# MetaFormer block: relative-position token mixing, gated projection, feed-forward network and residuals

A Trainium2 kernel in raw Bass, and a series of changes to it. Each change is traced through the code, then its result is given.

`rel_mlp` computes the relative-position kernel into `a_dram`, and `values` normalizes `x` and writes the SiLU of its `Wv` projection to `v_dram`. `convolve` multiplies `v` chunks by Toeplitz tiles `T` read back from `a_dram` and stores `y_dram`. `groups` then takes up to four token tiles per step, forms the gate `u`, multiplies it by `y`, projects into `acc`, and runs the feed-forward part of the preceding group in the same step. Each engine has its own instruction stream, and weights and activations are split into high and low parts for most of the matmuls. Counting semaphores order producers, consumers and buffer reuse; the sync engine issues nearly all loads, and the activation engine stores `v`.

## The inputs

The reference program's inputs, by name, type and shape:

~~~text
x: float32 [64, 14, 14, 512]
L0_conv_Wu: float32 [512, 1024]
L0_conv_bu: float32 [1024]
L0_conv_Wv: float32 [512, 1024]
L0_conv_bv: float32 [1024]
L0_conv_Wo: float32 [1024, 512]
L0_conv_bo: float32 [512]
L0_conv_rpe_pos_w: float32 [2, 512]
L0_conv_rpe_pos_b: float32 [512]
L0_conv_rpe_w1: float32 [512, 512]
L0_conv_rpe_b1: float32 [512]
L0_conv_rpe_w2: float32 [512, 512]
L0_conv_rpe_b2: float32 [512]
L0_conv_rpe_w3: float32 [512, 512]
L0_conv_rpe_b3: float32 [512]
L0_conv_rpe_out_w: float32 [512, 1024]
L0_conv_rpe_out_b: float32 [1024]
L0_ffn_fc1_w: float32 [2048, 512]
L0_ffn_fc1_b: float32 [2048]
L0_ffn_fc2_w: float32 [256, 2048]
L0_ffn_fc2_b: float32 [256]
~~~

## The kernel

This version passes the check below. Parts that the changes do not touch are left out, as marked.

~~~python
from contextlib import ExitStack
import numpy as np
import concourse.bass as bass
from concourse import mybir
F32 = mybir.dt.float32
F32R = mybir.dt.float32r
U32 = mybir.dt.uint32
ALU = mybir.AluOpType
ACT = mybir.ActivationFunctionType
P = 128
IMAGES, SIDE = 64, 14
POS = SIDE * SIDE
HALF = POS // 2
ROWS_HALF = SIDE // 2
TOKENS = IMAGES * POS
TILES = TOKENS // P
E = 512
EC = E // P
D = 1024
DC = D // P
HID = 2048
HC = HID // P
LL = E // 2
LC = LL // P
REL = 2 * SIDE - 1
NREL = REL * REL
W_REL = -(-NREL // 4) * 4
OT = -(-NREL // P)
CC = 16
CHUNKS = D // CC
VC = P
V_PIECES = 4
FIRST_PIECES = (0, 20, 40, 58, IMAGES)
MORE_PIECES = tuple(range(0, IMAGES + 1, IMAGES // V_PIECES))
TROWS = ROWS_HALF + SIDE
GT = 4
GROUPS = -(-TILES // GT)
# ... lines 38 to 40 left out
def rel_mlp(nc, d, env):
    L = 4
    HW = W_REL // 2
    PIECE = 2048
    W1_BANKS = LC * HID // 512
    with ExitStack() as ctx:
        sb = lambda n, s, t=F32: ctx.enter_context(nc.sbuf_tensor(n, s, t))
        sem = lambda n: ctx.enter_context(nc.semaphore(n))
# ... lines 49 to 55 left out
        H = [[sb(f"mlp_h{p}{i}", [P, EC, OT * P], F32R) for p in ("hi", "lo")] for i in range(2)]
        relu_sq = sb("mlp_relu_sq", [P, 2, 2, W_REL])
        relu, sq = relu_sq[:, 0], relu_sq[:, 1]
        T = sb("mlp_T", [P, OT * P])
        R = sb("mlp_R", [1, W_REL])
# ... lines 61 to 64 left out
        banks = [ctx.enter_context(nc.psum_tensor(f"mlp_ps{i}", [P, 512], F32)) for i in range(8)]
# ... lines 66 to 83 left out
        SPLIT_AT = {(0, 1): 0, (1, 1): 1, (2, 0): 2, (2, 1): 3, (2, 3): 4}
# ... lines 85 to 89 left out
        def _(sp):
            sp.dma_start(pos[:], d["rel_pos"]).then_inc(pos_loaded, 16)
            sp.dma_start(pos_w[0:2, :], d["L0_conv_rpe_pos_w"]).then_inc(pos_loaded, 16)
            sp.dma_start(pos_w[2:3, :], d["L0_conv_rpe_pos_b"].unsqueeze(0)).then_inc(pos_loaded, 16)
            for i in range(len(pieces)):
                sp.dma_start(stage[i], pieces[i][0]).then_inc(staged[i], 16)
                if i < L - 1:
                    sp.dma_start(bias[:, i, :], d[f"L0_conv_rpe_b{i + 1}"].unsqueeze(0)).then_inc(bias_loaded, 16)
            sp.dma_start(gamma[:], d["rel_gamma"]).then_inc(small_loaded, 16)
            b = d["L0_conv_rpe_out_b"]
            sp.dma_start(bout[:], bass.AP(b.tensor, 0, [[0, P], [1, D]])).then_inc(small_loaded, 16)
            sp.dma_start(interp[:], d["half_interpT"].rearrange("(k p) n -> p k n", p=P)).then_inc(small_loaded, 16)
            sp.dma_start(fc1[1], rows("fc1_wT")[:, 1, :]).then_inc(fc1_loaded[1], 16)
            sp.dma_start(env.wv_stage, rows("L0_conv_Wv")).then_inc(wv_staged, 16)
            sp.dma_start(env.ident[:], d["ident"]).then_inc(wv_staged, 16)
            for i in range(2):
                sp.dma_start(env.xA[i][:], d["x"][i * P:(i + 1) * P, :]).then_inc(env.xA_loaded[i], 16)
            sp.wait_ge(lo_ready, EC * L)
            sp.wait_ge(added, EC * L)
            sp.dma_start(fc1[0], rows("fc1_wT")[:, 0, :]).then_inc(fc1_loaded[0], 16)
            for t in range(OT):
                sp.wait_ge(a_ready, 2 * (t + 1))
                n = min(P, NREL - t * P)
                dst = bass.AP(env.a_dram.tensor, t * P * CC, [[CC, n], [NREL * CC, CHUNKS], [1, CC]])
                sp.dma_start(dst, env.a_tile[0:n, t, :].rearrange("p (k c) -> p k c", c=CC)).then_inc(env.a_stored, 16)
            for k in range(2, EC):
                sp.wait_ge(fc1_used, k - 1)
                sp.dma_start(fc1[k % 2], rows("fc1_wT")[:, k, :]).then_inc(fc1_loaded[k % 2], 16)
            for i in range(W1_BANKS):
                sp.wait_ge(w1_out[i % 2], i // 2 + 1)
                r, n = i // (HID // 512), i % (HID // 512)
                sp.dma_start(env.w1_dram[r * P:(r + 1) * P, n * 512:(n + 1) * 512], env.w1_tile[:, i, :]).then_inc(env.w1_stored, 16)
# ... lines 122 to 197 left out
        def _(act):
# ... lines 199 to 233 left out
            act.wait_ge(wv_staged, 32)
            act.wait_ge(a_prod, 2 * OT)
            nc.scalar.copy(env.wv[0][:], env.wv_stage).then_inc(wv_hi, 1)
            for i in range(1, W1_BANKS, 2):
# ... lines 238 to 240 left out
        def _(pool):
            for n, i in enumerate(SPLIT_AT.values()):
                pool.wait_ge(w_hi, n + 1)
                nc.gpsimd.tensor_tensor(pieces[i][2], stage[i], pieces[i][1].bitcast(F32), ALU.subtract).then_inc(w_lo, 1)
        @block.vector
        def _(dve):
            nc.vector.memset(ones[:], 1.0).then_inc(ones_set, 1)
            nc.vector.memset(T[:], E / P).then_inc(T_set, 1)
            for part in H[0] + H[1]:
                nc.vector.memset(part[:, :, W_REL:].bitcast(U32), 0)
            dve.wait_ge(T_set, 1)
            for l in range(L):
                for m in range(EC):
                    use = EC * l + m
                    dve.wait_ge(relu_ready, 2 * (use + 1))
                    nc.vector.tensor_tensor(H[l % 2][1][:, m, 0:W_REL], relu[:, use % 2], H[l % 2][0][:, m, 0:W_REL].bitcast(F32),
                                            ALU.subtract).then_inc(lo_ready, 1)
                    dve.wait_ge(squared, use + 1)
                    if m == 0 and l:
                        dve.wait_ge(summed, 2 * l)
                    elif m:
                        dve.wait_ge(added, use)
                    nc.vector.scalar_tensor_tensor(out=T[:, 0:W_REL], in0=T[:, 0:W_REL], scalar=RMS_EPS if m == 0 else 1.0,
                                                   in1=sq[:, use % 2], op0=ALU.mult, op1=ALU.add).then_inc(added, 1)
            dve.wait_ge(col_rooted, 1)
            nc.vector.reciprocal(cinv[:], crms[:]).then_inc(col_inverted, 1)
            dve.wait_ge(col_inverted, 1)
            dve.wait_ge(small_loaded, 48)
            nc.vector.tensor_tensor(coef[:], cinv[:], gamma[:], ALU.mult).then_inc(coef_ready, 1)
            dve.wait_ge(coef_ready, 1)
            for t in range(OT):
                dve.wait_ge(gb_ready, t + 1)
                for n in range(2):
                    dve.wait_ge(a_prod, 2 * t + n + 1)
                    a = env.a_tile[:, t, n * 512:(n + 1) * 512]
                    nc.vector.scalar_tensor_tensor(out=a, in0=banks[2 * (t % 3) + n][:], scalar=coef[:, t:t + 1],
                                                   in1=a, op0=ALU.mult, op1=ALU.add).then_inc(a_ready, 1)
            dve.wait_ge(wv_hi, 1)
            nc.vector.tensor_tensor(env.wv[1][:], env.wv_stage, env.wv[0][:].bitcast(F32), ALU.subtract)
            for i in range(0, W1_BANKS, 2):
                dve.wait_ge(w1_prod, i + 1)
                nc.vector.tensor_copy(env.w1_tile[:, i, :], banks[i][:]).then_inc(w1_out[0], 1)
def values(nc, d, env):
    with ExitStack() as ctx:
        sb = lambda n, s, t=F32: ctx.enter_context(nc.sbuf_tensor(n, s, t))
        sem = lambda n: ctx.enter_context(nc.semaphore(n))
# ... lines 287 to 293 left out
        xtl = [sb(f"xtlA{i}", [P, E], F32R) for i in range(2)]
        v = [sb(f"vA{i}", [P, D]) for i in range(2)]
        stat = [sb(f"statA{i}", [P, 6]) for i in range(2)]
        mv = [sb(f"mvA{i}", [P, 2]) for i in range(2)]
        var = [sb(f"varA{i}", [P, 1]) for i in range(2)]
        rstd = [sb(f"rstdA{i}", [P, 1]) for i in range(2)]
        psT = [ctx.enter_context(nc.psum_tensor(f"psTA{i}", [P, E], F32)) for i in range(2)]
        psV = [[ctx.enter_context(nc.psum_tensor(f"psVA{i}{n}", [P, 512], F32)) for n in range(2)] for i in range(2)]
        b_loaded, const_set = sem("bv_loaded"), sem("constA")
        WU_AFTER = 4
        WU_PARTS = EC
        wu_stage = env.x.rearrange("p i c -> p (i c)").rearrange("p (k n) -> p k n", n=D)
        wu_staged, wu_hi, wu_lo = sem("wu_staged"), sem("wu_hi_done"), sem("wu_lo_done")
        v_stored = [sem(f"vA_stored{i}") for i in range(2)]
        chain, mean_ready, var_ready, rstd_ready = sem("chainA"), sem("meanA"), sem("varA"), sem("rstdA")
        normed, turned, hi_ready, lo_ready = sem("normedA"), sem("turnedA"), sem("hiA"), sem("loA")
        v_prod, v_pre, v_act = sem("v_prod"), sem("v_pre"), sem("v_act")
        block = ctx.enter_context(nc.Block())
        PAIRS = TILES // 2
        def tiles_of(piece):
            return -(-FIRST_PIECES[piece + 1] * POS // P)
        def before_pair(piece):
            return min((tiles_of(piece) + 6) // 2, PAIRS)
        def first_pair(step):
            for s in range(2):
                step(0, s, True)
        def more_pairs(eng, step, lo, hi):
            with eng.Fori(lo, hi) as j:
                for s in range(2):
                    step(j, s, False)
        @block.sync
        def _(sp):
            def load(j, s, first):
                sp.wait_ge(normed, 2 * j + s - 1)
                sp.dma_start(x[s][:], d["x"][bass.ds((2 * j + s) * P, P), :]).then_inc(x_loaded[s], 16)
            def first_v(piece):
                stored = tiles_of(piece)
                for s in range(2):
                    sp.wait_ge(v_stored[s], 16 * ((stored + 1 - s) // 2))
                load_v(sp, nc, env, 0, 0, piece, FIRST_PIECES)
            b = d["L0_conv_bv"]
            sp.dma_start(bvb[:], bass.AP(b.tensor, 0, [[0, P], [1, D]])).then_inc(b_loaded, 16)
            def first_wu(half):
                if half:
                    sp.wait_ge(wu_lo, WU_PARTS // 2)
                src = d["L0_conv_Wu"].rearrange("(k p) n -> p k n", p=P)[:, half * EC // 2:(half + 1) * EC // 2, :]
                sp.dma_start(wu_stage, src).then_inc(wu_staged, 16)
            def first_x():
                sp.wait_ge(wu_lo, WU_PARTS)
                sp.dma_start(in_pairs(env.x, GT), token_pairs(d["x"], 0, GT)).then_inc(env.x_loaded, 16)
            sp.wait_ge(env.a_stored, 16 * OT)
            sp.wait_ge(env.w1_stored, 16 * LC * HID // 512)
            done = 1
            for i in range(2):
                at = before_pair(i)
                more_pairs(sp, load, done, at)
                first_v(i)
                more_pairs(sp, load, at, at + 2)
                load_T(sp, nc, env, i, i)
                more_pairs(sp, load, at + 2, at + WU_AFTER)
                first_wu(i)
                done = at + WU_AFTER
            more_pairs(sp, load, done, done + 6)
            first_x()
            more_pairs(sp, load, done + 6, before_pair(2))
            first_v(2)
            more_pairs(sp, load, before_pair(2), PAIRS)
            first_v(3)
        @block.gpsimd
        def _(pool):
            nc.gpsimd.memset(minus_half[:], -0.5).then_inc(const_set, 1)
            pool.wait_ge(const_set, 1)
            def root(j, s, first):
                pool.wait_ge(var_ready, 2 * j + s + 1)
                if not first:
                    pool.wait_ge(normed, 2 * j + s - 1)
                nc.gpsimd.tensor_tensor(rstd[s][:], var[s][:], minus_half[:], ALU.pow).then_inc(rstd_ready, 1)
            first_pair(root)
            done = 1
            for i in range(WU_PARTS):
                upto = before_pair(2 * i // WU_PARTS) + WU_AFTER + 1 + 2 * (i % (WU_PARTS // 2))
                more_pairs(pool, root, done, upto)
                done = upto
                pool.wait_ge(wu_staged, 16 * (2 * i // WU_PARTS + 1))
                k = slice(i * EC // WU_PARTS, (i + 1) * EC // WU_PARTS)
                staged = wu_stage[:, i % (WU_PARTS // 2), :].unsqueeze(1)
                nc.gpsimd.tensor_copy(env.wu[0][:, k, :], staged).then_inc(wu_hi, 1)
                root(upto, 0, False)
                pool.wait_ge(wu_hi, i + 1)
                nc.gpsimd.tensor_tensor(env.wu[1][:, k, :], staged, env.wu[0][:, k, :].bitcast(F32), ALU.subtract).then_inc(wu_lo, 1)
                root(upto, 1, False)
                done = upto + 1
            more_pairs(pool, root, done, PAIRS)
        @block.vector
        def _(dve):
            def norm(j, s, first):
                t = 2 * j + s
                dve.wait_ge(x_loaded[s], 16 * (j + 1) if not first else 16)
                nc.vector.bn_stats(stat[s][:], x[s][:]).then_inc(chain, 1)
                dve.wait_ge(chain, t + 1)
# ... lines 394 to 434 left out
        def _(pe):
            def turn(j, s, first):
                t = 2 * j + s
                pe.wait_ge(normed, t + 1)
                if not first:
                    pe.wait_ge(lo_ready, t - 1)
                for k in range(EC):
                    mm = nc.tensor.transpose(psT[s][:, k * P:(k + 1) * P], xn[s][:, k * P:(k + 1) * P], ident[:])
                mm.then_inc(turned, 1)
            def project(j, s, first):
                t = 2 * j + s
                pe.wait_ge(lo_ready, t + 1)
                if not first:
                    pe.wait_ge(v_pre, 2 * (t - 1))
                parts = [(xth[s], wvh), (xth[s], wvl), (xtl[s], wvh)]
                for n in range(2):
                    for k in range(EC):
                        for i, (a, b) in enumerate(parts):
                            mm = nc.tensor.matmul(psV[s][n][:], a[:, k * P:(k + 1) * P], b[:, k, n * 512:(n + 1) * 512],
                                                  start=(k == 0 and i == 0), stop=(k == EC - 1 and i == 2))
                mm.then_inc(v_prod, 1)
            turn(0, 0, True)
            turn(0, 1, True)
            project(0, 0, True)
            turn(1, 0, False)
            project(0, 1, True)
            turn(1, 1, False)
            with pe.Fori(1, PAIRS - 1) as j:
                for s in range(2):
                    project(j, s, False)
                    turn(j + 1, s, False)
            for s in range(2):
                project(PAIRS - 1, s, False)
        @block.scalar
        def _(act):
            def high(j, s, first):
                t = 2 * j + s
                act.wait_ge(turned, t + 1)
                if not first:
                    act.wait_ge(v_prod, t - 1)
                nc.scalar.copy(xth[s][:], psT[s][:]).then_inc(hi_ready, 1)
            def silu(j, s, first):
                t = 2 * j + s
                act.wait_ge(v_pre, 2 * (t + 1))
                nc.scalar.activation(v[s][:], v[s][:], ACT.Silu).then_inc(v_act, 1)
                act.wait_ge(v_act, t + 1)
                act.dma_start(env.v_dram[bass.ds(t * P, P), :], v[s][:]).then_inc(v_stored[s], 16)
            high(0, 0, True)
            high(0, 1, True)
            with act.Fori(1, PAIRS) as j:
                for s in range(2):
                    high(j, s, False)
                    silu(j - 1, s, False)
            for s in range(2):
                silu(PAIRS - 1, s, False)
            for s in range(2):
                act.wait_ge(v_stored[s], 16 * PAIRS)
def load_v(sp, nc, env, j, s, piece, bounds=MORE_PIECES):
    b0, b1 = bounds[piece:piece + 2]
    for kh in range(2):
        src = env.v_dram.rearrange("(b q) c -> q b c", q=POS)[
            kh * HALF:(kh + 1) * HALF, b0:b1, bass.ds((2 * j + s) * VC, VC)]
        sp.dma_start(env.v[s][:, kh, b0:b1, :], src).then_inc(env.v_loaded[s], 16)
def load_T(sp, nc, env, n, par):
    for p in range(ROWS_HALF):
        src = env.a_rows[bass.ds(n, 1), p]
        sp.dma_start(env.T[par][p * SIDE:(p + 1) * SIDE].rearrange("q (r s) c -> q r (s c)", r=TROWS),
                     src.rearrange("o q r f -> (o q) r f")).then_inc(env.T_loaded[par], 16)
def token_pairs(rows, g, nt):
    return rows[bass.ds(g * GT * P, nt * P), :].rearrange("(t p e) c -> p t (e c)", p=P, e=2)
def in_pairs(t, nt):
    return t[:, 0:nt, :].rearrange("p (t e) c -> p t (e c)", e=2)
def convolve(nc, d, env):
    VCH = D // VC
    TPV = VC // CC
    HQ = CC // 2
    BANKS = HQ // 2
    EARLY = 2
    with ExitStack() as ctx:
        sb = lambda n, s, t=F32: ctx.enter_context(nc.sbuf_tensor(n, s, t))
        sem = lambda n: ctx.enter_context(nc.semaphore(n))
        env.v.append(sb("vB1", [HALF, 2, IMAGES, VC]))
        v, T, v_loaded, T_loaded = env.v, env.T, env.v_loaded, env.T_loaded
        y = [sb(f"yB{i}", [P, HQ, POS]) for i in range(2)]
        ps = [ctx.enter_context(nc.psum_tensor(f"psB{i}", [P, 512], F32)) for i in range(2 * BANKS)]
        y_stored = [sem(f"yB_stored{i}") for i in range(2)]
        bank_ready, out_dve, out_act = sem("bank_ready"), sem("y_out_dve"), sem("y_out_act")
        block = ctx.enter_context(nc.Block())
        @block.sync
        def _(sp):
            def store_y(n, par):
                for h in range(2):
                    dst = env.y_dram.rearrange("(n h q) (b p) -> n h b q p", h=2, q=HQ, p=POS)[bass.ds(n, 1), h]
                    sp.dma_start(dst.rearrange("o b q p -> (o b) q p"), y[par][h * IMAGES:(h + 1) * IMAGES]).then_inc(y_stored[par], 16)
            def chunk(j, s, tt, first, last):
                n = 2 * TPV * j + TPV * s + tt
                if not (first and n < 2):
                    sp.wait_ge(bank_ready, BANKS * (n - 1))
                    load_T(sp, nc, env, n, tt % 2)
                if 2 <= tt < 2 + V_PIECES:
                    if s == 0:
                        if not (first and tt - 2 < EARLY):
                            load_v(sp, nc, env, j, 1, tt - 2)
                    elif not last:
                        load_v(sp, nc, env, j + 1, 0, tt - 2)
                if not (first and n < 2):
                    sp.wait_ge(out_dve, BANKS // 2 * (n - 1))
                    sp.wait_ge(out_act, BANKS // 2 * (n - 1))
                    store_y(n - 2, tt % 2)
            for piece in range(EARLY):
                load_v(sp, nc, env, 0, 1, piece)
            for s in range(2):
                for tt in range(TPV):
                    chunk(0, s, tt, True, False)
            with sp.Fori(1, VCH // 2 - 1) as j:
                for s in range(2):
                    for tt in range(TPV):
                        chunk(j, s, tt, False, False)
            for s in range(2):
                for tt in range(TPV):
# ... lines 555 to 562 left out
        def _(pe):
            def chunk(j, s, tt, first):
                n = 2 * TPV * j + TPV * s + tt
                par = tt % 2
                if tt == 0:
                    pe.wait_ge(v_loaded[s], 2 * V_PIECES * 16 * (j + 1))
                pe.wait_ge(T_loaded[par], ROWS_HALF * 16 * (TPV * j + TPV // 2 * s + tt // 2 + 1))
                for h in range(2):
                    for qq in range(BANKS):
                        bank = ps[par * BANKS + qq]
                        if h == 0 and not (first and n < 2):
                            pe.wait_ge(out_dve if qq % 2 == 0 else out_act, BANKS // 2 * (n - 2) + qq // 2 + 1)
                        for q in (2 * qq, 2 * qq + 1):
                            for kh in range(2):
                                c = h * HQ + q
                                mm = nc.tensor.matmul(bank[h * IMAGES:(h + 1) * IMAGES, (q % 2) * POS:(q % 2 + 1) * POS],
                                                      v[s][:, kh, :, tt * CC + c],
                                                      T[par][:, kh * HALF:kh * HALF + POS, c],
                                                      start=(kh == 0), stop=(kh == 1))
                        if h == 1:
                            mm.then_inc(bank_ready, 1)
            for s in range(2):
                for tt in range(TPV):
                    chunk(0, s, tt, True)
            with pe.Fori(1, VCH // 2) as j:
                for s in range(2):
                    for tt in range(TPV):
                        chunk(j, s, tt, False)
        def evacuate(eng, copy, done, odd):
            def chunk(j, s, tt, first):
                n = 2 * TPV * j + TPV * s + tt
# ... lines 594 to 596 left out
                for qq in range(odd, BANKS, 2):
                    eng.wait_ge(bank_ready, BANKS * n + qq + 1)
                    copy(y[par][:, 2 * qq:2 * qq + 2, ::-1],
                         ps[par * BANKS + qq][:, 0:2 * POS].rearrange("p (q n) -> p q n", q=2)).then_inc(done, 1)
            for s in range(2):
                for tt in range(TPV):
# ... lines 603 to 608 left out
        def _(dve):
            evacuate(dve, nc.vector.tensor_copy, out_dve, 0)
        @block.scalar
        def _(act):
            evacuate(act, nc.scalar.copy, out_act, 1)
def groups(nc, d, env):
    G = GT * P
    GP = G // 2
    YR, HR = 4, 3
    with ExitStack() as ctx:
        sb = lambda n, s, t=F32: ctx.enter_context(nc.sbuf_tensor(n, s, t))
        psum = lambda n: ctx.enter_context(nc.psum_tensor(n, [P, 512], F32))
        sem = lambda n: ctx.enter_context(nc.semaphore(n))
        ident, x, x_loaded = env.ident, env.x, env.x_loaded
        bu, b1 = sb("bu", [P, DC]), sb("b1", [P, HC])
        bo, b2 = sb("bo", [P, E]), sb("b2", [P, LL])
        minus_half = sb("minus_half", [P, GT])
        step_in, half_col, warm = sb("step_in", [P, 1]), sb("half_col", [P, 1]), sb("warm", [P, 2])
        xn, x1, r = (sb(n, [P, GT, E]) for n in ("xn", "x1", "r"))
# ... lines 628 to 660 left out
        CONSTS = 4
# ... lines 662 to 664 left out
            for i in range(2):
                k = slice(i * src.shape[1] // 2, (i + 1) * src.shape[1] // 2)
                pieces.append((src[:, k, :], hi[:, k, :], lo[:, k, :]))
        WO = 2
        def stage(i):
            k = pieces[i][0].shape[1]
            return (x1, r)[i % 2].rearrange("p i c -> p (i c)").rearrange("p (k n) -> p k n", k=k)
        def tiles(g):
            return max(0, min(GT, TILES - GT * g)) if g >= 0 else 0
        def iterations(eng, step):
            for g in range(3):
                step(g, tiles(g), tiles(g - 1), tiles(g - 2), tiles(g + 1), g)
            with eng.Fori(3, GROUPS - 2) as g:
                step(g, GT, GT, GT, GT, 3)
            for g in range(GROUPS - 2, GROUPS + 2):
                step(g, tiles(g), tiles(g - 1), tiles(g - 2), tiles(g + 1), 3)
        @block.sync
        def _(sp):
            def load_constants():
                for t, name in ((bu, "bu"), (b1, "b1")):
                    sp.dma_start(t[:], d[name]).then_inc(const_loaded, 16)
                for t, name, n in ((bo, "L0_conv_bo", E), (b2, "L0_ffn_fc2_b", LL)):
                    sp.dma_start(t[:], bass.AP(d[name].tensor, 0, [[0, P], [1, n]])).then_inc(const_loaded, 16)
            def load_x(g, nt):
                sp.dma_start(in_pairs(x, nt), token_pairs(x_rows, g, nt)).then_inc(x_loaded, 16)
            def load_y(g, m, nt):
                sp.dma_start(y[:, m % YR, 0:nt * P], env.y_dram[m * P:(m + 1) * P, bass.ds(g * G, nt * P)]).then_inc(y_loaded[m % YR], 16)
            for i, (src, _, _) in enumerate(pieces):
                if i == WO:
                    load_constants()
                    for m in range(YR):
                        load_y(0, m, GT)
                if i >= 2:
                    sp.wait_ge(w_lo, i - 1)
                sp.dma_start(stage(i), src).then_inc(staged[i % 2], 16)
            def step(g, cur, prev, last, nxt, age):
                if last:
                    sp.wait_ge(out_ready, GT // 2 * (g - 2) + last // 2)
                    sp.dma_start(token_pairs(out_rows, g - 2, last), in_pairs(r, last)).then_inc(out_stored, 16)
                if cur:
                    for m in range(YR, DC):
                        sp.wait_ge(z_made, DC * g + m - YR + 1)
                        load_y(g, m, cur)
                if nxt:
                    sp.wait_ge(bo_added, GT * g + cur)
                    load_x(g + 1, nxt)
                    for m in range(YR):
                        sp.wait_ge(z_made, DC * g + m + YR + 1)
                        load_y(g + 1, m, nxt)
            iterations(sp, step)
            sp.wait_ge(out_stored, 16 * GROUPS)
        @block.gpsimd
        def _(pool):
            nc.gpsimd.memset(minus_half[:], -0.5).then_inc(half_set, 1)
            pool.wait_ge(half_set, 1)
            def first_norm(g, nt):
                pool.wait_ge(var1_ready, g + 1)
                nc.gpsimd.tensor_tensor(rstd1[:, 0:nt], var1[:, 0:nt], minus_half[:, 0:nt], ALU.pow).then_inc(rstd1_ready, 1)
            first_norm(0, GT)
            pool.wait_ge(const_loaded, 16 * CONSTS)
            def step(g, cur, prev, last, nxt, age):
                if prev:
                    pool.wait_ge(var2_ready, g)
                    nc.gpsimd.tensor_tensor(rstd2[:, 0:prev], var2[:, 0:prev], minus_half[:, 0:prev], ALU.pow).then_inc(rstd2_ready, 1)
                for i in range(GT):
                    if i % 2 and i < prev:
                        pool.wait_ge(s_ready, GT * (g - 1) + i + 1)
                        if age >= 2:
                            pool.wait_ge(rest_ready, g - 1)
                        nc.gpsimd.tensor_tensor(s4[:, i // 2, :], s[:, i - 1, :], s[:, i, :], ALU.add).then_inc(s4_ready, 1)
                    if i < cur:
                        if i == 0:
                            pool.wait_ge(xn_ready, GT * g + cur)
                            if age == 0:
                                pool.wait_ge(w_lo, len(pieces) - 1)
                        if prev:
                            pool.wait_ge(r_ready, GT * (g - 1) + i + 1)
                        nc.gpsimd.tensor_tensor(x1[:, i, :], x[:, i, :], bo[:], ALU.add).then_inc(bo_added, 1)
                if nxt:
                    first_norm(g + 1, nxt)
            iterations(pool, step)
        @block.tensor
        def _(pe):
            def turn(g, i, age):
                pe.wait_ge(xn_ready, GT * g + i + 1)
                if age:
# ... lines 751 to 758 left out
            def step(g, cur, prev, last, nxt, age):
                n, pairs = cur * P, prev * P // 2
                def make_u(m):
                    if m == 0:
                        pe.wait_ge(xtl_ready, GT * g + cur)
                    if m >= 2:
                        pe.wait_ge(u_ready, DC * g + m - 1)
                    elif age >= 2:
                        pe.wait_ge(h_act, 2 * HC * (g - 1))
                    for k in range(EC):
                        c = slice(m * P, (m + 1) * P)
# ... lines 770 to 772 left out
                def make_ll():
                    pe.wait_ge(s4_ready, GT // 2 * (g - 1) + prev // 2)
                    if age >= 2:
                        pe.wait_ge(lln_ready, g - 1)
# ... lines 777 to 781 left out
                def use_z(q):
                    if age == 0 and q == 0:
                        pe.wait_ge(w_lo, WO)
                    pe.wait_ge(zl_ready, DC * g + q + 1)
                    for i in range(cur):
                        t = slice(i * P, (i + 1) * P)
# ... lines 788 to 792 left out
                def make_h(m):
# ... lines 794 to 797 left out
                    if m >= 2:
                        pe.wait_ge(h_act, 2 * (HC * (g - 1) + m - 1))
                    elif cur:
                        pe.wait_ge(u_ready, DC * g + DC - 1 + m)
                    else:
                        pe.wait_ge(h_act, 2 * HC * (g - 1))
                    for k in range(LC):
                        c = slice(m * P, (m + 1) * P)
# ... lines 806 to 808 left out
                def use_h(q):
                    pe.wait_ge(hl_ready, HC * (g - 1) + q + 1)
                    for t in range(prev // 2):
                        c = slice(t * P, (t + 1) * P)
                        mm = three(ffn[t][:, 0:LL], [h[:, q % HR, c] for h in (hh, hl)], [w[:, q, :] for w in env.w2],
                                   q == 0, q == HC - 1)
                    mm.then_inc(h_used, 1)
                for m in range(DC):
                    if cur:
                        make_u(m)
                    if prev and m == DC - 1:
                        make_ll()
                    if cur and m >= 1:
                        use_z(m - 1)
                if prev:
                    make_h(0)
                    make_h(1)
                if cur:
                    use_z(DC - 1)
                for m in range(2, HC):
# ... lines 829 to 840 left out
        def _(act):
# ... lines 842 to 853 left out
            def high_ll(g, pairs):
                act.wait_ge(ll_prod, g)
                nc.scalar.copy(llh[:, :, 0:pairs], ffn[1][:].rearrange("p (c t) -> p c t", c=LC)[:, :, 0:pairs]).then_inc(llh_ready, 1)
            def step(g, cur, prev, last, nxt, age):
                n, pairs = cur * P, prev * P // 2
                if cur:
                    for m in range(DC):
                        act.wait_ge(u_prod, DC * g + m + 1)
                        if age or m >= 2:
                            act.wait_ge(zl_ready, DC * g + m - 1)
                        nc.scalar.activation(u[:, m % 2, 0:n], work[m % 2][:, 0:n], ACT.Silu, bias=bu[:, m:m + 1]).then_inc(u_ready, 1)
                        if age == 0 and WO + m < len(pieces):
# ... lines 866 to 869 left out
                for m in range(HC):
                    if m >= HC - GT and m - (HC - GT) < nxt:
                        high(g + 1, m - (HC - GT))
                    if prev:
                        act.wait_ge(h_prod, HC * (g - 1) + m + 1)
                        if age >= 2 or m >= 2:
                            act.wait_ge(hl_ready, HC * (g - 1) + m - 1)
                        if age >= 2 or m >= HR:
                            act.wait_ge(h_used, HC * (g - 1) + m - HR + 1)
                        for dst in (hf[:, m % 2, 0:pairs], hh[:, m % HR, 0:pairs]):
                            nc.scalar.activation(dst, work[m % 2][:, 0:pairs], ACT.Gelu, bias=b1[:, m:m + 1]).then_inc(h_act, 1)
# ... lines 881 to 884 left out
        def _(dve):
            def statistics(g, lo, hi, src, stat, done):
                for i in range(lo, hi):
                    nc.vector.bn_stats(stat[:, i, :], src[:, i, :]).then_inc(done, 1)
            def variances(g, nt, stat, stats, mv, means, var, eps, done):
                dve.wait_ge(stats, GT * g + nt)
                nc.vector.memset(step_in[:], 0.0)
                for i in range(nt):
                    nc.vector.bn_aggr(mv[:, i, :], stat[:, i, :]).then_inc(means, 1)
                dve.wait_ge(means, GT * g + nt)
                nc.vector.tensor_scalar(var[:, 0:nt], mv[:, 0:nt, 1], eps, None, ALU.add).then_inc(done, 1)
            def norm(i):
                nc.vector.tensor_scalar(xn[:, i, :], x[:, i, :], mv1[:, i, 0:1], rstd1[:, i:i + 1],
                                        ALU.subtract, ALU.mult).then_inc(xn_ready, 1)
            def low(g, i):
                dve.wait_ge(xth_ready, GT * g + i + 1)
                t = slice(i * P, (i + 1) * P)
                nc.vector.tensor_tensor(xtl[:, :, t], acc[i][:].rearrange("p (k t) -> p k t", k=EC),
                                        xth[:, :, t].bitcast(F32), ALU.subtract).then_inc(xtl_ready, 1)
            def second_norm(g, i, age):
                if age >= 2 and i == 0:
                    dve.wait_ge(s4_ready, GT // 2 * g)
# ... lines 907 to 916 left out
                nc.vector.tensor_tensor(r[:, i, :], r[:, i, :], x1[:, i, :], ALU.add).then_inc(r_ready, 1)
            dve.wait_ge(x_loaded, 16)
            statistics(0, 0, GT, x, stat1, stats1)
            variances(0, GT, stat1, stats1, mv1, means1, var1, LN1_EPS, var1_ready)
# ... lines 921 to 923 left out
            def split_low(i):
                dve.wait_ge(w_hi, i + 1)
                nc.vector.tensor_tensor(pieces[i][2], stage(i), pieces[i][1].bitcast(F32), ALU.subtract).then_inc(w_lo, 1)
# ... lines 927 to 933 left out
            dve.wait_ge(b2_halved, 1)
            def next_norm(g, nt, stage):
                if stage in (0, 1):
                    if stage == 0:
                        dve.wait_ge(x_loaded, 16 * (g + 1))
                    statistics(g, 2 * stage, min(2 * stage + 2, nt), x, stat1, stats1)
                elif stage == 2:
                    variances(g, nt, stat1, stats1, mv1, means1, var1, LN1_EPS, var1_ready)
                else:
                    if stage == 3:
                        dve.wait_ge(rstd1_ready, g + 1)
                        dve.wait_ge(turned, GT * g)
                    for i in range(2 * (stage - 3), min(2 * (stage - 3) + 2, nt)):
                        norm(i)
            def first_sum(g, i):
                dve.wait_ge(acc_ready, GT * g + i + 1)
                dve.wait_ge(bo_added, GT * g + i + 1)
                nc.vector.tensor_tensor(x1[:, i, :], acc[i][:], x1[:, i, :], ALU.add).then_inc(x1_ready, 1)
            NORM_AT = (4, 5, 6, 8, 9)
            FIRST_NORM_AT = {6: (0, 1), 7: (2, 3, 4)}
            def add_sum(g, t):
                blocks = r[:, 2 * t:2 * t + 2, :].rearrange("p e (c w) -> p e c w", w=2)
                add = lln[:, t, :].unsqueeze(1).unsqueeze(3).broadcast_to([P, 2, LL, 2])
                nc.vector.tensor_tensor(blocks, blocks, add, ALU.add).then_inc(out_ready, 1)
            def step(g, cur, prev, last, nxt, age):
                n, pairs = cur * P, prev * P // 2
                for m in range(DC):
                    if m < last // 2:
                        if m == 0:
# ... lines 963 to 965 left out
                    if cur:
                        dve.wait_ge(u_ready, DC * g + m + 1)
                        dve.wait_ge(y_loaded[m % YR], 16 * (DC // YR * g + m // YR + 1))
                        z = u[:, m % 2, 0:n]
                        nc.vector.tensor_tensor(z.rearrange("c (t e p) -> c t e p", e=2, p=P), z.rearrange("c (t e p) -> c t e p", e=2, p=P),
                                                y[:, m % YR, 0:n].rearrange("c (t p e) -> c t e p", e=2, p=P), ALU.mult).then_inc(z_made, 1)
                        dve.wait_ge(z_made, DC * g + m + 1)
                        if m >= 2:
                            dve.wait_ge(wo_used, (DC - 1) * g + m - 1)
                        elif age:
                            dve.wait_ge(acc_ready, GT * g)
                        nc.vector.tensor_copy(zh[:, m % 2, 0:n], z).then_inc(zh_ready, 1)
                        dve.wait_ge(zh_ready, DC * g + m + 1)
                        nc.vector.tensor_tensor(zl[:, m % 2, 0:n], z, zh[:, m % 2, 0:n].bitcast(F32), ALU.subtract).then_inc(zl_ready, 1)
                        if age == 0 and WO + m < len(pieces):
                            split_low(WO + m)
                        if age == 0 and m in FIRST_NORM_AT:
                            for stage_of_norm in FIRST_NORM_AT[m]:
                                next_norm(g + 1, nxt, stage_of_norm)
                    if prev:
                        if 0 < m < 3:
                            dve.wait_ge(x1_ready, GT * (g - 1) + prev)
                            statistics(g - 1, 2 * m - 2, min(2 * m, prev), x1, stat2, stats2)
                            if m == 2:
                                variances(g - 1, prev, stat2, stats2, mv2, means2, var2, LN2_EPS, var2_ready)
                        elif 3 <= m < 3 + prev:
                            second_norm(g - 1, m - 3, age)
                        if m == DC - 1:
# ... lines 994 to 1002 left out
                for m in range(HC):
                    if prev:
                        dve.wait_ge(h_act, 2 * (HC * (g - 1) + m + 1))
                        if age >= 2 or m >= HR:
                            dve.wait_ge(h_used, HC * (g - 1) + m - HR + 1)
                        nc.vector.tensor_tensor(hl[:, m % HR, 0:pairs], hf[:, m % 2, 0:pairs], hh[:, m % HR, 0:pairs].bitcast(F32),
                                                ALU.subtract).then_inc(hl_ready, 1)
                    if m < cur:
                        first_sum(g, m)
                    if nxt and age and m in NORM_AT:
                        next_norm(g + 1, nxt, NORM_AT.index(m))
                    if m >= HC - GT and m - (HC - GT) < nxt:
                        low(g + 1, m - (HC - GT))
                if prev:
                    dve.wait_ge(h_used, HC * g)
                    dve.wait_ge(rest_ready, g)
                    for t in range(prev // 2):
                        ins = nc.vector.scalar_tensor_tensor(out=lln[:, t, :], in0=ffn[t][:, 0:LL], scalar=0.5, in1=lln[:, t, :],
                                                             op0=ALU.mult, op1=ALU.add)
                    ins.then_inc(lln_ready, 1)
            iterations(dve, step)
def metaformer(nc, d):
    env = Env()
    env.a_dram = nc.dram_tensor("rel_kernel", [CHUNKS, NREL, CC], F32).ap()
    env.v_dram = nc.dram_tensor("v_scratch", [TOKENS, D], F32).ap()
    env.y_dram = nc.dram_tensor("y_scratch", [D, TOKENS], F32).ap()
    env.a_rows = bass.AP(env.a_dram.tensor, 0, [[NREL * CC, CHUNKS], [REL * CC, ROWS_HALF], [CC, SIDE], [REL * CC, TROWS], [1, SIDE * CC]])
    env.w1_dram = nc.dram_tensor("w1_scratch", [LL, HID], F32).ap()
    with ExitStack() as ctx:
        sem = lambda n: ctx.enter_context(nc.semaphore(n))
# ... lines 1033 to 1036 left out
        parts = lambda n, s, **side: [ctx.enter_context(nc.sbuf_tensor(f"{n}_{part}", s, F32R, **side)) for part in ("hi", "lo")]
        env.ident = ctx.enter_context(nc.sbuf_tensor("ident", [P, P], F32, side="right"))
        with ExitStack() as first:
            shared = env.shared = first.enter_context(nc.sbuf_tensor("v_chunk0", [P, 2 * IMAGES * VC], F32))
# ... lines 1041 to 1046 left out
            with ExitStack() as second:
                env.wv = [second.enter_context(nc.sbuf_tensor(n, [P, EC, D], F32R)) for n in ("wv_hi", "wv_lo")]
                env.xA = [second.enter_context(nc.sbuf_tensor(f"xA{i}", [P, E], F32)) for i in range(2)]
                rel_mlp(nc, d, env)
                env.x = ctx.enter_context(nc.sbuf_tensor("x", [P, GT, E], F32, side="right"))
                env.wu = parts("wu", [P, EC, D], side="right")
                env.T = [first.enter_context(nc.sbuf_tensor(f"T{i}", [HALF, TROWS * SIDE, CC], F32, side="right")) for i in range(2)]
# ... lines 1054 to 1077 left out
def kernel(**inputs):
# ... lines 1079 to 1089 left out
    d = {n: nc.dram_tensor("in_" + n, a.shape, mybir.dt.from_np(a.dtype), kind="ExternalInput").ap() for n, a in arrays.items()}
    d["out"] = nc.dram_tensor("out", (TOKENS, E), F32, kind="ExternalOutput").ap()
# ... lines 1092 to 1095 left out
~~~

## The check

Each version is built for the chip and then run in the instruction-level simulator with its race detector on. The run must end, and the outputs must be finite and agree with the reference within bounds. A version can fail by a data race (a PSUM bank conflict among them), a semaphore race, a deadlock, NaN or inf, wrong values, a read of memory that it has not written, or a refusal by the build. The simulator fills memory that was never written with NaN and refuses most reads of bytes that still belong to an earlier tile.

## Change 1, to the kernel above

~~~diff
--- before.py
+++ after.py
@@ -509,7 +509,6 @@
     TPV = VC // CC
     HQ = CC // 2
     BANKS = HQ // 2
-    EARLY = 2
     with ExitStack() as ctx:
         sb = lambda n, s, t=F32: ctx.enter_context(nc.sbuf_tensor(n, s, t))
         sem = lambda n: ctx.enter_context(nc.semaphore(n))
@@ -533,16 +532,13 @@
                     load_T(sp, nc, env, n, tt % 2)
                 if 2 <= tt < 2 + V_PIECES:
                     if s == 0:
-                        if not (first and tt - 2 < EARLY):
-                            load_v(sp, nc, env, j, 1, tt - 2)
+                        load_v(sp, nc, env, j, 1, tt - 2)
                     elif not last:
                         load_v(sp, nc, env, j + 1, 0, tt - 2)
                 if not (first and n < 2):
                     sp.wait_ge(out_dve, BANKS // 2 * (n - 1))
                     sp.wait_ge(out_act, BANKS // 2 * (n - 1))
                     store_y(n - 2, tt % 2)
-            for piece in range(EARLY):
-                load_v(sp, nc, env, 0, 1, piece)
             for s in range(2):
                 for tt in range(TPV):
                     chunk(0, s, tt, True, False)
@@ -706,11 +702,11 @@
                         sp.wait_ge(z_made, DC * g + m - YR + 1)
                         load_y(g, m, cur)
                 if nxt:
-                    sp.wait_ge(bo_added, GT * g + cur)
-                    load_x(g + 1, nxt)
                     for m in range(YR):
                         sp.wait_ge(z_made, DC * g + m + YR + 1)
                         load_y(g + 1, m, nxt)
+                    sp.wait_ge(bo_added, GT * g + cur)
+                    load_x(g + 1, nxt)
             iterations(sp, step)
             sp.wait_ge(out_stored, 16 * GROUPS)
         @block.gpsimd
@@ -950,7 +946,6 @@
                 dve.wait_ge(bo_added, GT * g + i + 1)
                 nc.vector.tensor_tensor(x1[:, i, :], acc[i][:], x1[:, i, :], ALU.add).then_inc(x1_ready, 1)
             NORM_AT = (4, 5, 6, 8, 9)
-            FIRST_NORM_AT = {6: (0, 1), 7: (2, 3, 4)}
             def add_sum(g, t):
                 blocks = r[:, 2 * t:2 * t + 2, :].rearrange("p e (c w) -> p e c w", w=2)
                 add = lln[:, t, :].unsqueeze(1).unsqueeze(3).broadcast_to([P, 2, LL, 2])
@@ -979,9 +974,6 @@
                         nc.vector.tensor_tensor(zl[:, m % 2, 0:n], z, zh[:, m % 2, 0:n].bitcast(F32), ALU.subtract).then_inc(zl_ready, 1)
                         if age == 0 and WO + m < len(pieces):
                             split_low(WO + m)
-                        if age == 0 and m in FIRST_NORM_AT:
-                            for stage_of_norm in FIRST_NORM_AT[m]:
-                                next_norm(g + 1, nxt, stage_of_norm)
                     if prev:
                         if 0 < m < 3:
                             dve.wait_ge(x1_ready, GT * (g - 1) + prev)
@@ -1009,7 +1001,7 @@
                                                 ALU.subtract).then_inc(hl_ready, 1)
                     if m < cur:
                         first_sum(g, m)
-                    if nxt and age and m in NORM_AT:
+                    if nxt and m in NORM_AT:
                         next_norm(g + 1, nxt, NORM_AT.index(m))
                     if m >= HC - GT and m - (HC - GT) < nxt:
                         low(g + 1, m - (HC - GT))
~~~

The change drops the early `load_v` calls for the second `v` buffer, issues `load_x` after the next group's `load_y` calls, and moves the first group's `next_norm` stages into the `HC` loop. Two things are to be checked: whether `load_x(g + 1, nxt)` can issue before the vector engine must pass its `x_loaded` wait, and whether `v_loaded[1]` reaches the count that `convolve`'s `chunk` awaits.

In step `g` the sync engine waits `z_made` up to `DC * g + 8`, then `bo_added`, then issues `load_x(g + 1, nxt)`. The vector engine raises `z_made` eight times in its `DC` loop. Stage 0 of `next_norm`, which waits `x_loaded`, now runs for every `g` that has a next group in the `HC` loop at `m` = 4, the first entry of `NORM_AT`. The pool adds behind `bo_added` need `xn_ready` for group `g`, `r_ready` from `second_norm` in the `DC` loop, and in step 0 `w_lo` from `split_low` in that loop. The pool's waits ahead of and between those adds, `var2_ready` and `s_ready`, come from that loop too, and `rest_ready` at `g - 1` is one that the vector engine has itself awaited at the end of step `g - 1`. None of these needs the new `x`, so the load issues ahead of the wait it serves.

`TPV` is 8 and `V_PIECES` is 4. With `s == 0` in round 0, `tt` = 2 to 5 issues four `load_v` calls of two DMAs each, and 8 times 16 gives the 128 awaited at `tt == 0` of `chunk(0, 1, 0, True)`. The last call stands behind `bank_ready` 16, raised by chunks 0 to 3. Those read `v[0]`, filled by `first_v`, so the second buffer's loads need nothing from itself.

Verdict: it passes the check.

Result: the version passed the check.

## Change 2, on top of change 1

~~~diff
--- before.py
+++ after.py
@@ -300,7 +300,6 @@
         psT = [ctx.enter_context(nc.psum_tensor(f"psTA{i}", [P, E], F32)) for i in range(2)]
         psV = [[ctx.enter_context(nc.psum_tensor(f"psVA{i}{n}", [P, 512], F32)) for n in range(2)] for i in range(2)]
         b_loaded, const_set = sem("bv_loaded"), sem("constA")
-        WU_AFTER = 4
         WU_PARTS = EC
         wu_stage = env.x.rearrange("p i c -> p (i c)").rearrange("p (k n) -> p k n", n=D)
         wu_staged, wu_hi, wu_lo = sem("wu_staged"), sem("wu_hi_done"), sem("wu_lo_done")
@@ -333,32 +332,24 @@
                 load_v(sp, nc, env, 0, 0, piece, FIRST_PIECES)
             b = d["L0_conv_bv"]
             sp.dma_start(bvb[:], bass.AP(b.tensor, 0, [[0, P], [1, D]])).then_inc(b_loaded, 16)
-            def first_wu(half):
-                if half:
-                    sp.wait_ge(wu_lo, WU_PARTS // 2)
-                src = d["L0_conv_Wu"].rearrange("(k p) n -> p k n", p=P)[:, half * EC // 2:(half + 1) * EC // 2, :]
-                sp.dma_start(wu_stage, src).then_inc(wu_staged, 16)
-            def first_x():
-                sp.wait_ge(wu_lo, WU_PARTS)
-                sp.dma_start(in_pairs(env.x, GT), token_pairs(d["x"], 0, GT)).then_inc(env.x_loaded, 16)
-            sp.wait_ge(env.a_stored, 16 * OT)
-            sp.wait_ge(env.w1_stored, 16 * LC * HID // 512)
             done = 1
-            for i in range(2):
-                at = before_pair(i)
-                more_pairs(sp, load, done, at)
-                first_v(i)
-                more_pairs(sp, load, at, at + 2)
-                load_T(sp, nc, env, i, i)
-                more_pairs(sp, load, at + 2, at + WU_AFTER)
-                first_wu(i)
-                done = at + WU_AFTER
-            more_pairs(sp, load, done, done + 6)
-            first_x()
-            more_pairs(sp, load, done + 6, before_pair(2))
-            first_v(2)
-            more_pairs(sp, load, before_pair(2), PAIRS)
-            first_v(3)
+            for piece in range(V_PIECES):
+                upto = before_pair(piece)
+                more_pairs(sp, load, done, upto)
+                done = upto
+                if piece == 0:
+                    sp.wait_ge(env.a_stored, 16 * OT)
+                    sp.wait_ge(env.w1_stored, 16 * LC * HID // 512)
+                first_v(piece)
+                if piece < 2:
+                    load_T(sp, nc, env, piece, piece)
+                    if piece:
+                        sp.wait_ge(wu_lo, WU_PARTS // 2)
+                    src = d["L0_conv_Wu"].rearrange("(k p) n -> p k n", p=P)[:, piece * EC // 2:(piece + 1) * EC // 2, :]
+                    sp.dma_start(wu_stage, src).then_inc(wu_staged, 16)
+                elif piece == 2:
+                    sp.wait_ge(wu_lo, WU_PARTS)
+                    sp.dma_start(in_pairs(env.x, GT), token_pairs(d["x"], 0, GT)).then_inc(env.x_loaded, 16)
         @block.gpsimd
         def _(pool):
             nc.gpsimd.memset(minus_half[:], -0.5).then_inc(const_set, 1)
@@ -371,7 +362,7 @@
             first_pair(root)
             done = 1
             for i in range(WU_PARTS):
-                upto = before_pair(2 * i // WU_PARTS) + WU_AFTER + 1 + 2 * (i % (WU_PARTS // 2))
+                upto = before_pair(2 * i // WU_PARTS) + 2 + 2 * (i % (WU_PARTS // 2))
                 more_pairs(pool, root, done, upto)
                 done = upto
                 pool.wait_ge(wu_staged, 16 * (2 * i // WU_PARTS + 1))
~~~

The change folds the sync engine's loads in `values` into one loop over pieces, moves the `a_stored` and `w1_stored` waits behind the first `x` loads, and has `root` stop earlier for each `Wu` part. Two things are to be checked: whether every `wu_staged` and `wu_lo` wait can be met from work already issued, and whether everything touching `a_dram` or `w1_tile`'s memory stays ordered behind those stores.

`before_pair` gives 18, 34, 47 and 49. The first `Wu` load follows `x` loads through pair 17 and `first_v(0)`, which needs tiles 0 to 30 stored. `silu(15, 0)` follows `high(16, 0)`, tile 32, and tiles through 35 are loaded. The pool engine awaits `wu_staged` 16 only behind roots below pair 20, and 32 only behind roots below 36, so each covers the pairs loaded by then. `wu_lo` reaches 2 after `root(22, 0)`, inside the loads through pair 33, and 4 after `root(38, 0)`, inside those through 46. No wait closes a circle.

`load_T` reads `a_dram` through `env.a_rows`. It, `load_v`, both `Wu` loads and the `env.x` load follow both store waits in the sync stream. The Trainium skill, page "DMA: Bandwidth & Descriptors", states that semaphore waits happen on the issuing sequencer before dispatch. The pool's `env.wu` writes follow `wu_staged`. The loads moved ahead write only `x[s]`, and pair 0 passes `norm`, `turn` and `high` with no wait on those stores at all. The later steps write `psV`, `vA0`, `vA1` and `v_dram`, while the two stores read `env.a_tile` and `env.w1_tile`.

Verdict: it passes the check.

Result: the version passed the check.

## Change 3, to the kernel above

~~~diff
--- before.py
+++ after.py
@@ -706,11 +706,11 @@
                         sp.wait_ge(z_made, DC * g + m - YR + 1)
                         load_y(g, m, cur)
                 if nxt:
-                    sp.wait_ge(bo_added, GT * g + cur)
-                    load_x(g + 1, nxt)
                     for m in range(YR):
                         sp.wait_ge(z_made, DC * g + m + YR + 1)
                         load_y(g + 1, m, nxt)
+                    sp.wait_ge(bo_added, GT * g + cur)
+                    load_x(g + 1, nxt)
             iterations(sp, step)
             sp.wait_ge(out_stored, 16 * GROUPS)
         @block.gpsimd
@@ -950,7 +950,7 @@
                 dve.wait_ge(bo_added, GT * g + i + 1)
                 nc.vector.tensor_tensor(x1[:, i, :], acc[i][:], x1[:, i, :], ALU.add).then_inc(x1_ready, 1)
             NORM_AT = (4, 5, 6, 8, 9)
-            FIRST_NORM_AT = {6: (0, 1), 7: (2, 3, 4)}
+            FIRST_NORM_AT = {5: (0, 1), 6: (2,), 7: (3, 4)}
             def add_sum(g, t):
                 blocks = r[:, 2 * t:2 * t + 2, :].rearrange("p e (c w) -> p e c w", w=2)
                 add = lln[:, t, :].unsqueeze(1).unsqueeze(3).broadcast_to([P, 2, LL, 2])
~~~

The change issues `load_x` after the next group's `load_y` calls and spreads the first group's `next_norm` stages over `m` = 5, 6 and 7. Two things are to be checked: whether the `z_made` counts awaited ahead of `load_x` are reached before the vector engine waits on `x_loaded`, and whether `rstd1_ready` can be raised before stage 3 waits on it.

In step 0 the sync engine waits `z_made` 1 to 4 for `load_y(0, 4)` to `load_y(0, 7)`, then 5, 6, 7 and 8 for the four `load_y(1, m, nxt)` calls, and only then reaches `bo_added` and `load_x(1, nxt)`. The vector engine raises `z_made` once per `m`, so after `m` = 5 it stands at 6. In that same pass `FIRST_NORM_AT` calls stage 0, which waits `x_loaded` for 32. `first_x` in `values` has given 16, and the next 16 come from `load_x(1, nxt)`.

The seventh `z_made` belongs to `m` = 6, behind that wait. The sync engine therefore stops at `z_made` 7, for `m` = 2, with `load_x` still ahead of it. Vector waits for sync and sync waits for vector.

For the second place, stage 2 at `m` = 6 raises `var1_ready` to 2, on which the pool's `first_norm(1, nxt)` raises `rstd1_ready`, one pass before stage 3. That order is sound, but it is never reached: the pool stays at `var1_ready` 2 and the tensor engine's `use_z(6)` at `zl_ready` 7.

Verdict: it deadlocks.

Result: the version deadlocked.

~~~text
DeadlockException: Deadlock detected!
simulate(): machine quiescent with 51 timeline(s) still parked — deadlock:
  core 0 I-5329: parked on SemWait { wait: SyncWait { sync_type: semaphore, id: 189, ant_name: Some("z_made"), wait_mode: sem_ge_imm, wait_value: Some(7), wait_reg: None }, receive_overhead_ns: 0 }
  core 0 I-5528: parked on SemWait { wait: SyncWait { sync_type: semaphore, id: 176, ant_name: Some("var1_ready"), wait_mode: sem_ge_imm, wait_value: Some(2), wait_reg: None }, receive_overhead_ns: 35 }
  core 0 I-5530: parked on DeviceAcquire { device: Engine { engine: Pool, component: WAIT_STAGE }, role: OTHER, parts: DeviceParts { mask: 65535, mode: 0 } }
  core 0 I-5532: parked on DeviceAcquire { device: Engine { engine: Pool, component: WAIT_STAGE }, role: OTHER, parts: DeviceParts { mask: 65535, mode: 0 } }
[cut]
~~~

## Change 4, to the kernel above

~~~diff
--- before.py
+++ after.py
@@ -950,7 +950,7 @@
                 dve.wait_ge(bo_added, GT * g + i + 1)
                 nc.vector.tensor_tensor(x1[:, i, :], acc[i][:], x1[:, i, :], ALU.add).then_inc(x1_ready, 1)
             NORM_AT = (4, 5, 6, 8, 9)
-            FIRST_NORM_AT = {6: (0, 1), 7: (2, 3, 4)}
+            FIRST_NORM_AT = {5: (0, 1), 6: (2,), 7: (3, 4)}
             def add_sum(g, t):
                 blocks = r[:, 2 * t:2 * t + 2, :].rearrange("p e (c w) -> p e c w", w=2)
                 add = lln[:, t, :].unsqueeze(1).unsqueeze(3).broadcast_to([P, 2, LL, 2])
~~~

The change moves the first group's `next_norm` stages 0 and 1 to `m` = 5 and stage 2 to `m` = 6, leaving stages 3 and 4 at `m` = 7. Two things are to be checked: whether `bo_added` can release `load_x(1, nxt)` without vector work behind the `x_loaded` wait, and whether `stat1`, `mv1` and `var1` are free when the moved stages overwrite them.

In step 0 the sync engine waits `z_made` only up to 4, for `load_y(0, 7)`, before it waits `bo_added` 4 and issues `load_x(1, nxt)`. The vector engine has raised `z_made` six times when stage 0 waits `x_loaded` 32 at `m` = 5. The pool adds need the constants, `xn_ready` 4 and `w_lo` at `len(pieces) - 1`. `split_low(WO + m)` runs in passes 0 to 3, ahead of the stage, so pieces through index 5 are covered, and two halves each of the output and two feed-forward weights make six. `bo_added` needs nothing behind the wait.

That same chain frees the buffers. `x_loaded` 32 follows `bo_added` 4, which follows `xn_ready` 4, so every `norm` of group 0 has finished reading `mv1` and `rstd1`. `stat1` was last read by the `bn_aggr` calls, whose `means` count 4 is awaited inside `variances`. `var1` was read by the pool `pow` that made the `rstd1` those `norm` calls consumed. Stages 0 to 2 therefore overwrite finished data, and stage 2 still precedes stage 3.

Verdict: it passes the check.

Result: the version passed the check.

## Change 5, to the kernel above

~~~diff
--- before.py
+++ after.py
@@ -816,7 +816,7 @@
                 for m in range(DC):
                     if cur:
                         make_u(m)
-                    if prev and m == DC - 1:
+                    if prev and m == DC - 2:
                         make_ll()
                     if cur and m >= 1:
                         use_z(m - 1)
~~~

The change has the tensor engine call `make_ll` one iteration of the `DC` loop sooner, after `make_u(DC - 2)` and ahead of `use_z(DC - 3)`. Two things are to be checked: whether `s4_ready` can reach its count without the `wo_used` increments that now follow `make_ll`, and whether the `ffn` bank that `make_ll` writes has no earlier reader left at that point.

`make_ll` waits `s4_ready` at `GT // 2 * (g - 1) + prev // 2`. The pool raises it from `s_ready`, whose last tile comes from `second_norm(g - 1, 3, age)` in the vector engine's pass `m` = 6. That pass waits `u_ready` at `DC * g + 7`, fed by `make_u(6)`, and `wo_used` at `(DC - 1) * g + 5`, fed by `use_z(0)` to `use_z(4)`. The tensor engine issues `use_z(4)` in its pass 5 and `make_u(6)` just ahead of `make_ll`. The first `wo_used` left behind `make_ll` is that of `use_z(5)`, awaited in vector pass 7. The pool's adds between the two sums need `r_ready`, raised by the same `second_norm` calls, and `rest_ready` at `g - 1` was awaited by the vector engine at the end of step `g - 1`. The count is reached.

`high_ll` reads the result from `ffn[1]`. The bank's earlier contents are the feed-forward sums that `use_h` wrote in step `g - 1`, read by the vector engine's last loop of that step. That loop raises `lln_ready`, and `make_ll` waits it at `g - 1` once `age >= 2`; with `age` 1 no earlier sums exist. No reader is left.

Verdict: it passes the check.

Result: the version passed the check.

## Change 6, on top of change 2

~~~diff
--- before.py
+++ after.py
@@ -362,7 +362,7 @@
             first_pair(root)
             done = 1
             for i in range(WU_PARTS):
-                upto = before_pair(2 * i // WU_PARTS) + 2 + 2 * (i % (WU_PARTS // 2))
+                upto = (20 if i < WU_PARTS // 2 else 30) + 2 * (i % (WU_PARTS // 2))
                 more_pairs(pool, root, done, upto)
                 done = upto
                 pool.wait_ge(wu_staged, 16 * (2 * i // WU_PARTS + 1))
~~~

The change replaces the `before_pair` expression for the pairs at which the pool engine splits `Wu` with fixed starts, 20 for the first half and 30 for the second. Two things are to be checked: whether the `root` calls ahead of each `wu_staged` wait suffice for the sync engine to reach that load, and whether `done` and `upto` give each pair exactly one `root` per slot.

`before_pair(1)` is 34, so the sync engine issues `x` loads through pair 33 and `first_v(1)` before the second `Wu` load that takes `wu_staged` from 16 to 32. The pool engine's stops are now 20, 22, 30 and 32. At `i` = 2 it has run roots for pairs 0 to 29, which is 60 increments of `rstd_ready`, and then waits `wu_staged` 32. The next root, `root(30, 0, False)`, stands behind that wait.

The vector engine's `norm` for tile 60 needs the `rstd` of that root, so `normed` stays at 60. The sync engine's `load` for pair 31, slot 0, waits `normed` at `2 * j + s - 1`, which is 61. The `Wu` load comes after it. Pool waits for sync, sync waits for vector, and vector waits for pool.

At the second place, the ranges are 1 to 19, 21, 23 to 29, 31 and 33 to 48, with pairs 20, 22, 30 and 32 rooted inline and pair 0 in `first_pair`. Each pair gets one root per slot, so only the early stop at 30 breaks the kernel.

Verdict: it deadlocks.

Result: the version deadlocked.

~~~text
DeadlockException: Deadlock detected!
simulate(): machine quiescent with 6 timeline(s) still parked — deadlock:
  Core 0: DVE waits for PL, PL waits for SP, SP waits for DVE.
  The program has branches, so an instruction said to be still to come may never run.
  Core 0: DVE is stuck at I-1415 (RegisterAlu, just before kernel.py:392): rstdA (Sem153) is 60 and must be >= 61. PL I-1284 (TensorTensor, kernel.py:361) would add 1, but comes 2 instructions after I-1281, where PL is stuck; 7 more instructions would add to it.
  Core 0: PL is stuck at I-1281 (TensorCopy, kernel.py:371): wu_staged (Sem145) is 16 and must be >= 32. SP I-1128 (DMACopy, kernel.py:349) would add 16, but comes 16 instructions after I-10435, where SP is stuck.
[cut]
~~~

## Change 7, on top of change 1

~~~diff
--- before.py
+++ after.py
@@ -341,24 +341,17 @@
             def first_x():
                 sp.wait_ge(wu_lo, WU_PARTS)
                 sp.dma_start(in_pairs(env.x, GT), token_pairs(d["x"], 0, GT)).then_inc(env.x_loaded, 16)
+            extra = [(before_pair(3), lambda: first_v(3)), (before_pair(2), lambda: first_v(2)), (before_pair(1) + 10, first_x)]
+            for i in range(2):
+                extra += [(before_pair(i), lambda i=i: first_v(i)), (before_pair(i) + 2, lambda i=i: load_T(sp, nc, env, i, i)),
+                          (before_pair(i) + WU_AFTER, lambda i=i: first_wu(i))]
             sp.wait_ge(env.a_stored, 16 * OT)
             sp.wait_ge(env.w1_stored, 16 * LC * HID // 512)
             done = 1
-            for i in range(2):
-                at = before_pair(i)
-                more_pairs(sp, load, done, at)
-                first_v(i)
-                more_pairs(sp, load, at, at + 2)
-                load_T(sp, nc, env, i, i)
-                more_pairs(sp, load, at + 2, at + WU_AFTER)
-                first_wu(i)
-                done = at + WU_AFTER
-            more_pairs(sp, load, done, done + 6)
-            first_x()
-            more_pairs(sp, load, done + 6, before_pair(2))
-            first_v(2)
-            more_pairs(sp, load, before_pair(2), PAIRS)
-            first_v(3)
+            for pair, extra_load in sorted(extra, key=lambda e: e[0]):
+                more_pairs(sp, load, done, pair)
+                done = pair
+                extra_load()
         @block.gpsimd
         def _(pool):
             nc.gpsimd.memset(minus_half[:], -0.5).then_inc(const_set, 1)
~~~

The change puts the extra loads of `values` into a list of pair and function, sorts it by pair, and issues each after the `x` loads up to its pair. Two things are to be checked: whether the sorted order keeps each load behind the work its semaphore waits need, and whether each lambda calls its load with its own `i` while the `x` loads cover every pair up to `PAIRS`.

`before_pair` gives 18, 34, 47 and 49, so the list's keys sort to 18, 20, 22, 34, 36, 38, 44, 47 and 49, all distinct. They stand for `first_v(0)`, `load_T` 0, `first_wu(0)`, `first_v(1)`, `load_T` 1, `first_wu(1)`, `first_x`, `first_v(2)` and `first_v(3)`. The pool engine stops for `Wu` behind roots below 23, 25, 39 and 41. `first_wu(0)` follows loads through pair 21, which those roots cover. `first_wu(1)` waits `wu_lo` 2, raised after `root(25, 0)`, inside the loads through pair 37. `first_x` waits 4, raised after `root(41, 0)`, inside the loads through 43. Each `first_v` finds at least five tiles loaded beyond its last stored one, where `silu` follows the `high` of two tiles on, or all 98.

The three lambdas in the loop bind `i=i` as a default, so each keeps its own value; the other entries use literals or the function itself. `key=lambda e: e[0]` compares only numbers. `more_pairs(sp, load, done, pair)` runs 1 to 18 and onward with `done = pair`, ending at 49, which is `PAIRS`, so every pair is loaded once.

Verdict: it passes the check.

Result: the version passed the check.

## Change 8, on top of change 7

~~~diff
--- before.py
+++ after.py
@@ -502,6 +502,7 @@
     TPV = VC // CC
     HQ = CC // 2
     BANKS = HQ // 2
+    EARLY = 2
     with ExitStack() as ctx:
         sb = lambda n, s, t=F32: ctx.enter_context(nc.sbuf_tensor(n, s, t))
         sem = lambda n: ctx.enter_context(nc.semaphore(n))
@@ -525,7 +526,8 @@
                     load_T(sp, nc, env, n, tt % 2)
                 if 2 <= tt < 2 + V_PIECES:
                     if s == 0:
-                        load_v(sp, nc, env, j, 1, tt - 2)
+                        if not (first and tt - 2 < EARLY):
+                            load_v(sp, nc, env, j, 1, tt - 2)
                     elif not last:
                         load_v(sp, nc, env, j + 1, 0, tt - 2)
                 if not (first and n < 2):
~~~

The change restores `EARLY` in `convolve` and skips the `load_v` calls for the second `v` buffer's first `EARLY` pieces in the first round. Two things are to be checked: whether `v_loaded[1]` reaches the count that the tensor engine awaits at `tt == 0`, and whether every image of `v[1]` is written before the matmuls read it.

`load_v` issues two DMAs of 16, so a piece adds 32 to `v_loaded[1]`. In round 0 with `s == 0`, `tt` = 2 and 3 meet `first and tt - 2 < EARLY` and are skipped; `tt` = 4 and 5 load pieces 2 and 3. No other line of `convolve` loads pieces 0 and 1 of `v[1]` for round 0, so the count is 64. The tensor engine awaits `2 * V_PIECES * 16 * (j + 1)`, which is 128, at `tt == 0` of `chunk(0, 1, 0, True)`.

Chunks 0 to 7 have then raised `bank_ready` to 32. The sync engine passes chunk 8, which needs 28, and chunk 9, which needs 32, and stops in chunk 10 at 36. The next `load_v` into `v[1]` comes in round 1, at chunk 18. The tensor engine waits for that load, and the sync engine waits for chunk 8 of the tensor engine.

For the second place, `MORE_PIECES` starts 0, 16, 32, so images 0 to 31 of `v[1]` are unwritten in round 0. That is a second fault, but the wait stands ahead of every matmul that would read them.

Verdict: it deadlocks.

Result: the version deadlocked.

~~~text
DeadlockException: Deadlock detected!
simulate(): machine quiescent with 9 timeline(s) still parked — deadlock:
  Core 0: PE waits for SP, SP waits for PE.
  The program has branches, so an instruction said to be still to come may never run.
  Core 0: PE is stuck at I-3560 (EventSemaphore, just before kernel.py:569): v_loaded1 (Sem103) is 64 and must be >= 128. SP I-2259 (DMACopy, kernel.py:490) would add 16, but comes 128 instructions after I-2015, where SP is stuck; 15 more instructions would add to it.
  Core 0: SP is stuck at I-2015 (DMACopy, kernel.py:494): bank_ready (Sem163) is 32 and must be >= 36. PE I-3583 (Matmult, kernel.py:569) would add 1, but comes 20 instructions after I-3560, where PE is stuck; 95 more instructions would add to it.
[cut]
~~~
